# A change to a kernel

A Trainium2 kernel in raw Bass. Each change is traced through the code before it is run; then its result is given, and at the end why.

## The inputs

From the reference program:

~~~python
kernel_name = 'mk_recurrent_d2_jaxref_r8_3aef9d'
~~~

The reference program's inputs, by name, type and shape:

~~~text
L0_attn_hidden_states: float32 [8, 512, 128]
L0_attn_W_q: float32 [128, 128]
L0_attn_W_k: float32 [128, 128]
L0_attn_W_v: float32 [128, 128]
L0_attn_W_b: float32 [128, 4]
L0_attn_conv_w_q: float32 [128, 4]
L0_attn_conv_w_k: float32 [128, 4]
L0_attn_conv_w_v: float32 [128, 4]
L0_attn_fir_short_w: float32 [4, 32, 3]
L0_attn_fir_long_w: float32 [4, 32, 31]
L0_attn_W_fuse1: float32 [512, 256]
L0_attn_b_fuse1: float32 [256]
L0_attn_W_fuse2: float32 [256, 16]
L0_attn_b_fuse2: float32 [16]
L0_attn_others_log_tau: float32 [4]
L0_attn_norm_w: float32 [32]
L0_attn_W_o: float32 [128, 128]
L0_ffn_gate_w: float32 [128, 8]
L0_ffn_gate_b: float32 [8]
L0_ffn_w1: float32 [8, 128, 512]
L0_ffn_b1: float32 [8, 512]
L0_ffn_w2: float32 [8, 512, 128]
L0_ffn_b2: float32 [8, 128]
L0_ffn_ws1: float32 [128, 512]
L0_ffn_bs1: float32 [512]
L0_ffn_ws2: float32 [512, 128]
L0_ffn_bs2: float32 [128]
L1_attn_Wq: float32 [128, 128]
L1_attn_bq: float32 [128]
L1_attn_Wk: float32 [128, 128]
L1_attn_bk: float32 [128]
L1_ffn_bn_gamma: float32 [128]
L1_ffn_bn_beta: float32 [128]
L1_ffn_w_q: float32 [2048, 128]
L1_ffn_keys_p: float32 [8, 32, 2, 128]
L1_ffn_down: float32 [8192, 128]
L1_ffn_up: float32 [8192, 128]
~~~

## The kernel

This version passes the check below. Parts that the changes do not touch are left out, as marked.

~~~python
from contextlib import ExitStack
import numpy as np
import concourse.bass as bass
from concourse import mybir
F32 = mybir.dt.float32
U32 = mybir.dt.uint32
I32 = mybir.dt.int32
ALU = mybir.AluOpType
ACT = mybir.ActivationFunctionType
AX = mybir.AxisListType
NB, L, D = 8, 512, 128
TOK = NB * L
P = 128
TPB = L // P
NT = TOK // P
H, DK = 4, 32
C = 32
NCH = L // C
ITEMS = NB * NCH
PADV = 30
VW = PADV + L
E, HID = 8, 512
NX = E + 1
MB = HID // P
MT = 2
TT = MT * P
NTL = (2 * TOK + E * (TT - 1)) // TT
# ... lines 28 to 30 left out
NTB = 23
# ... lines 32 to 38 left out
def shape_constants():
# ... lines 40 to 42 left out
    parts = [
# ... lines 44 to 53 left out
        np.broadcast_to(np.repeat(np.arange(NTL), E)[None, :], (P, NTL * E)),
# ... lines 55 to 60 left out
NROUTE = O_TILE + NTL * E
# ... lines 62 to 66 left out
def gated_two_layer_kernel(nc, a, out):
    ctx = ExitStack()
    with ctx:
# ... lines 70 to 77 left out
        stats = sb("stats", [P, NT, 6])
        mean = sb("mean", [P, NT])
        rstd = sb("rstd", [P, NT])
        lntmp = sb("lntmp", [P, 3, NT])
# ... lines 82 to 88 left out
        acc = sb("acc", [P, NT, D])
        bnc_t = sb("bnc", [P, 4])
        scal = sb("scal", [P, 4 * NT + H])
        eb1 = sb("eb1", [P, EWN, MB])
        eb2_t = sb("eb2", [1, EWN * D])
        slot = ctx.enter_context(nc.sbuf_tensor("slot", [P, 2 * NT], U32))
        eid = ctx.enter_context(nc.sbuf_tensor("eid", [P, NTL], I32))
        RA = sb("RA", [P, NT * D])
# ... lines 97 to 99 left out
        RW = sb("RW", [P, 2 * NX * HID])
# ... lines 101 to 105 left out
        gl = sb("gl", [P, NT, E])
        banks = ctx.enter_context(nc.psum_tensor("bank", [P, 8 * 512], F32))
        pb = [banks[:, i * 512:(i + 1) * 512] for i in range(8)]
# ... lines 109 to 124 left out
        ws1 = RW[:, 0:HID]
        ws2 = RW[:, HID:2 * HID].rearrange("p (m d) -> p m d", m=MB)
        hS = RH[:, 0:MB * L].rearrange("p (m l) -> p m l", m=MB)
        xn = RW[:, 4096:8192].rearrange("p (t d) -> p t d", d=D)
        rc = RW[:, 8192:8192 + NROUTE]
        assert 8192 + NROUTE <= 2 * NX * HID
        ew1 = RW[:, 4096:6144].rearrange("p (k n) -> p k n", k=EWN)
        ew2 = RW[:, 6144:8192].rearrange("p (k m d) -> p k m d", k=EWN, m=MB)
# ... lines 133 to 141 left out
        xs_d = nc.dram_tensor("xs_d", (NTL * TT, D), F32, kind="Internal").ap()
        ys_d = nc.dram_tensor("ys_d", (NTL * TT, D), F32, kind="Internal").ap()
        s = {}
        def S(name):
            if name not in s:
                s[name] = sem(name)
            return s[name]
# ... lines 149 to 153 left out
        def h_slot(j):
            return j % 2 if j < NTB else 0
# ... lines 156 to 168 left out
        beta_sb = acc[0:H, :, :].rearrange("p t d -> p (t d)")
        rank = pb[7][:, :].rearrange("p (s t e) -> p s t e", s=2, t=NT)
        RZ = NT // 2
        run = [RA[:, k:k + (RZ + NT) * E].rearrange("p (t e) -> p t e", e=E) for k in (512, 896)]
        place = RA[:, 1280:1536].rearrange("p (t e) -> p t e", e=E)
        rtmp = RA[:, 1536:1536 + NTL * E]
        rsum = RA[:, 2048:2048 + 256]
        CW = 3 + L
        pads = RF[:, 0:6 * CW].rearrange("p (r s l) -> p r s l", r=2, s=3)
        cacc = RF[:, 6 * CW:6 * CW + 6 * L].rearrange("p (r s l) -> p r s l", r=2, s=3)
        rn = RW[:, 3072:4096]
        sq = RW[:, 1024:3072].rearrange("p (r l) -> p r l", r=2)
        KX = RP[:, 0:2 * L].rearrange("p (r n c) -> p r n c", r=2, n=4)
        kv_in = [x.rearrange("p (s n c) -> p s n c", s=2, n=NCH)
                 for x in (RA[:, 6 * L:8 * L], RF[:, 6 * CW + 6 * L:6 * CW + 8 * L])]
        kt = RT[:, :].rearrange("p (r n c) -> p r n c", r=2, n=NCH)
        cst = RA[:, 0:2 * NCH * 3 * C].rearrange("p (r n s c) -> p r n s c", r=2, n=NCH, s=3)
        blocks4 = blocks.rearrange("p (h c) -> p h c", h=H)
        vtok = vT[:, :, PADV:VW]
        tw = scal[:, 0:4 * NT].rearrange("p (n t) -> p n t", n=4)
        itau = scal[:, 4 * NT:4 * NT + H]
        SW = NB * P
# ... lines 191 to 197 stand in the diff
        U4 = RS[:, 0:NB * C].rearrange("p (b c) -> p b c", b=NB)
        S4 = RS[:, NB * C:2 * NB * C].rearrange("p (b c) -> p b c", b=NB)
        kq5 = RK[:, :].rearrange("p (b n s c) -> p b n s c", b=NB, n=NCH, s=2)
        zero = RS[:, 2 * NB * C:]
        hidT = RH[:, 0:4 * L].rearrange("p (r m l) -> p r m l", r=2, m=2)
        lg = RH[:, 4 * L:5 * L].rearrange("p (t h c) -> p t h c", t=NT, h=H)
        PG = RH[:, 5 * L:6 * L].rearrange("p (t c h) -> p t c h", t=NT, c=4)
        TH = TPB * H
        others = RH[:, 6 * L:6 * L + 3 * TH].rearrange("p (t h c) -> p t h c", h=H, c=3)
        osum, pval, pscale = (RH[:, 6 * L + k * TH:6 * L + (k + 1) * TH].rearrange("p (t h) -> p t h", h=H)
                              for k in (3, 4, 5))
        FG = 11
        Pst = RW[:, 0:8 * L].rearrange("p (r q c d) -> p r q c d", r=2, q=TPB, c=4)
        mC = RW[:, 8 * L:12 * L].rearrange("p (c l) -> p c l", c=4)
        oT = RW[:, 12 * L:14 * L].rearrange("p (r l) -> p r l", r=2)
        sqo = RW[:, 14 * L:15 * L]
        rr = RW[:, 15 * L:16 * L]
        oN = RW[:, 16 * L:17 * L]
        xr = RW[:, 17 * L:18 * L].rearrange("p (q d) -> p q d", q=TPB)
        sgt = RP[:, 0:L].rearrange("p (q d) -> p q d", q=TPB)
        CONVC = 2 * 12
        ACCC = 2 * TPB
        FIRS = [("s", 0), ("l", 0), ("s", 1), ("l", 1), ("s", 2)] + [("l", k) for k in range(2, 31)]
# ... lines 221 to 226 stand in the diff
            with eng.Fori(1, NB // 2) as pair:
                for r in range(2):
                    body(pair * 2 + r, r, True, True, True, True)
            body(NB, 0, False, True, True, False)
            body(NB + 1, 1, False, False, True, False)
        HP = 2
        diag = RA[:, :].rearrange("p (h x) -> p h x", h=H)[:, :, 0:C * C:C + 1]
        def substitute(eng, hs, done, prod_at, k0):
            n_h = hs.stop - hs.start
            rows_of = att[:, hs]
            scale = beta_it[:, hs, :]
            eng.tensor_tensor(rows_of, rows_of, scale.unsqueeze(2).to_broadcast([P, n_h, C, C]),
                              ALU.mult).then_inc(done, 1)
            for j in range(1, C - 1):
                n = C - 1 - j
                prod = prod_at[:, 0:n_h * j * n].rearrange("p (h k i) -> p h k i", h=n_h, k=j)
                eng.wait_ge(done, k0 + 2 * j - 1)
                eng.tensor_tensor(prod, rows_of[:, :, j, j + 1:C].unsqueeze(2).to_broadcast([P, n_h, j, n]),
                                  rows_of[:, :, 0:j, j].unsqueeze(3).to_broadcast([P, n_h, j, n]),
                                  ALU.mult).then_inc(done, 1)
# ... lines 247 to 293 left out
        qk = RW[:, 0:2048].rearrange("p (r s l) -> p r s l", r=2, s=2)
        Pr = RW[:, 2048:3072].rearrange("p (r l) -> p r l", r=2)
        PT = RW[:, 3072:4096].rearrange("p (r n s) -> p r n s", r=2, n=TPB)
        xsum = RW[:, 5120:6144].rearrange("p (b d) -> p b d", b=NB)
        atmp = RW[:, 4352:4608].rearrange("p (r d) -> p r d", r=2)
        ac = RW[:, 4608:4640].rearrange("p (r n) -> p r n", r=TPB)
# ... lines 300 to 303 left out
        Z = RW[:, 0:PH * NE].rearrange("p (k e) -> p k e", k=PH)
        SG = banks[:, 4 * 512:8 * 512].rearrange("p (k e) -> p k e", k=RING)
        sim = RW[:, 8192:9216].rearrange("p (r h s k) -> p r h s k", r=2, h=PH, s=2)
# ... lines 307 to 315 left out
        def exists(b, q, ahead):
            return not isinstance(b, int) or b * TPB + q + ahead < NT
# ... lines 318 to 330 left out
        def final(b):
            return isinstance(b, int) and b == NB - 1
        def sync_layer1(sp):
            with sp.Fori(0, NB) as b:
                sp.wait_ge(S("y_done"), b + 1)
                sp.dma_start(out_d[bass.ds(b, 1)].squeeze(0), acc[:, bass.ds(b * TPB, TPB), :]).then_inc(S("out_done"), 16)
            sp.wait_ge(S("out_done"), 16 * NB)
        def pool_layer1(pool):
# ... lines 339 to 351 left out
            with pool.Fori(0, NB) as b:
                bt = bass.ds(b * TPB, TPB)
                pool.wait_ge(S("y_mul"), b + 1)
                pool.tensor_tensor(acc[:, bt, :], acc[:, bt, :], s1[:, bt, :], ALU.add).then_inc(S("y_done"), 1)
        def tensor_layer1(pe):
# ... lines 357 to 417 left out
            pe.wait_ge(S("at_o"), NT + CREDIT)
            def scores_of(b, q, r):
# ... lines 420 to 422 left out
                if not (isinstance(b, int) and t < 3):
# ... lines 424 to 430 left out
            def output_of(b, q):
# ... lines 432 to 434 left out
                pe.wait_ge(S("sm_ready"), min(t + 4, NT + 1) if isinstance(b, int) else t + 4)
                pe.wait_ge(S("a_ready"), min(2 * t + (EB + 4), NB * EB + 2) if isinstance(b, int) else 2 * t + (EB + 4))
# ... lines 437 to 469 left out
        def scalar_layer1(act):
# ... lines 471 to 478 left out
            act.wait_ge(S("sc_o"), NCH + CREDIT)
# ... lines 480 to 524 left out
            act.wait_ge(S("at_o"), NT + CREDIT)
            def scores_in(b, q, r):
                t = b * TPB + q
                if not (isinstance(b, int) and t < 2):
# ... lines 529 to 560 left out
            act.wait_ge(S("o2_done"), NT + 1)
            def gate_out(b):
                ob = o2[:, bass.ds(b * TPB, TPB), :]
                act.activation(ob, ob, ACT.Silu).then_inc(S("g2_ready"), 1)
# ... lines 565 to 567 left out
        def vector_layer1(dve):
# ... lines 569 to 572 left out
            moments(dve, acc, ("ln2_v", "ln2_var", "ln2_std", "ln2_done"), [])
            def renormed(b, r):
                dve.wait_ge(S("x2_copied"), b + 1)
                for q in range(TPB):
                    op = normed(dve, xst[:, r, q, :], acc, b * TPB + q)
# ... lines 578 to 675 left out
        def _(sp):
            for k in range(4):
                sp.dma_start(x_in[:, k * (NT // 4):(k + 1) * (NT // 4), :],
# ... lines 679 to 694 left out
            sp.dma_start(xs_d.rearrange("(p k r) d -> p k (r d)", p=P, r=6),
                         RS[:, 0:6 * D].unsqueeze(1).to_broadcast([P, NTL * TT // (6 * P), 6 * D])).then_inc(S("xs_zero"), 16)
# ... lines 697 to 714 left out
            def tile_next(j):
                if j + EWN < NTL:
                    sp.wait_ge(S("ye_mm"), j + 1)
                    expert_of(j + EWN)
                    weights_in(j + EWN)
                if j + EWN < NTL:
                    sp.wait_ge(S("xt_mm"), j + 1)
                    sp.wait_ge(S(f"ld_xg{j % 2}"), 16 * ((j + 2) // 2 + 1))
                    rows_in(j + EWN)
                sp.wait_ge(S("ye_ready"), j + 1)
                sp.dma_start(ys_d[j * TT:(j + 1) * TT].rearrange("(q p) d -> p q d", p=P), yE[:, j % 2]).then_inc(S(f"ys_out{j % 2}"), 16)
            def chunk_out(b):
# ... lines 727 to 729 left out
                sp.dma_start(gram_d[b * NCH:(b + 1) * NCH].rearrange("n h j i -> (h j) n i"),
                             cst[:, r, :, 0, :]).then_inc(S(f"cst_out{r}"), 16)
                sp.dma_start(lv_d[:, b * NCH:(b + 1) * NCH], cst[:, r, :, 1:3, :]).then_inc(S(f"cst_out{r}"), 16)
            for b in range(NB):
                if b == NB - 1:
                    sp.wait_ge(S("route"), ROUTED)
                    sp.wait_ge(S("scattered"), 16 * 2 * NT)
# ... lines 737 to 740 left out
                        expert_of(j)
                        weights_in(j)
                chunk_out(b)
            for r in range(2):
                sp.wait_ge(S(f"cst_out{r}"), 16 * NB + 32)
            sp.wait_ge(S("k_turned"), NB + CREDIT)
            sp.dma_start(att[:, :, :, :], gram_d).then_inc(S("ld_att"), 16)
            for j in range(NTB):
                tile_next(j)
            sp.wait_ge(S("inv_out"), 16)
            sp.wait_ge(S("scan_zero"), 3)
            inv_n = inv_d.rearrange("(b n) h j i -> n h j b i", b=NB)
            lv_n = lv_d.rearrange("p (b n) s c -> p b n s c", b=NB)
            def chunk_in(n, r):
                sp.wait_ge(S("sc_u"), n + 1)
                for h in range(H):
                    sp.dma_start(Gb[r][h * C:(h + 1) * C, :, h * C:(h + 1) * C],
                                 inv_n[n, h]).then_inc(S(f"ld_g{r}"), 16)
                sp.wait_ge(S("sc_o"), n + 1)
                sp.dma_start(lv[:, r], lv_n[:, :, n]).then_inc(S(f"ld_lv{r}"), 16)
            chunk_in(0, 0)
            chunk_in(1, 1)
            for n in range(NCH):
                if NTB + n < NTL:
                    tile_next(NTB + n)
# ... lines 766 to 772 stand in the diff
            sync_layer1(sp)
        @block.gpsimd
        def _(pool):
            pool.memset(pads[:, 0, :, 0:3], 0.0).then_inc(S("zeros"), 1)
            pool.memset(pads[:, 1, :, 0:3], 0.0).then_inc(S("zeros"), 1)
            pool.memset(vT[:, :, 0:PADV], 0.0).then_inc(S("zeros"), 1)
            pool.memset(RS[:, :], 0.0).then_inc(S("zeros"), 1)
            pool.wait_ge(S("ld_const"), 80)
            pool.wait_ge(S("route"), ROUTED)
            pool.wait_ge(S("xs_zero"), 16)
            def scatter(n):
                t, k = n // 2, n % 2
                pool.indirect_dma_start(xs_d, bass.IndirectOffsetOnAxis(ap=slot[:, k * NT + t:k * NT + t + 1], axis=0),
                                        xn[:, t, :], None).then_inc(S("scattered"), 16)
            for n in range(SCAT0):
                scatter(n)
            for b in range(NB):
                for q in range(TPB):
                    pool.wait_ge(S("nrm_done"), b + 1 + CREDIT)
                    pool.wait_ge(S("gram_mm"), b * TPB + (q + 1))
                    pool.tensor_tensor(
                        KX[:, q % 2].rearrange("p n (h c) -> p n h c", h=H),
                        kq[:, b * NCH + q * 4:b * NCH + q * 4 + 4, 0, :].unsqueeze(2).to_broadcast([P, 4, H, C]),
                        blocks4.unsqueeze(1).to_broadcast([P, 4, H, C]), ALU.mult).then_inc(S("kx_ready"), 1)
                    n = SCAT0 + 2 * (b * TPB + q)
                    for m in range(n, min(n + 2, 2 * NT)):
                        scatter(m)
            pool.wait_ge(S("ld_att"), 16)
            pool.wait_ge(S("beta_in"), 16)
            substitute(pool, slice(0, HP), S("subst"), RP[:, 0:HP * 256], 0)
            pool.wait_ge(S("inv_ready"), 2)
            pool.dma_start(inv_d, att[:, :, :, :]).then_inc(S("inv_out"), 16)
            pool.wait_ge(S("gram_a"), NB + CREDIT)
            pool.memset(Gb[0], 0.0).then_inc(S("scan_zero"), 1)
            pool.memset(Gb[1], 0.0).then_inc(S("scan_zero"), 1)
            pool.memset(zero, 0.0).then_inc(S("scan_zero"), 1)
            def keys_spread(n):
                pool.wait_ge(S("sc_s"), n + 1)
                pool.tensor_tensor(
                    Kb[:, n % 2].rearrange("p b (h c) -> p b h c", h=H),
# ... lines 813 to 830 stand in the diff
                pool.wait_ge(S("fz_n"), b + 1)
                pool.tensor_tensor(mC[:, 0], mC[:, 0], mC[:, 1], ALU.add).then_inc(S("fz_add"), 1)
                pool.tensor_tensor(mC[:, 2], mC[:, 2], mC[:, 3], ALU.add).then_inc(S("fz_add"), 1)
                pool.wait_ge(S("fz_add"), 3 * b + 2 + 3)
                pool.tensor_tensor(oT[:, r], mC[:, 0], mC[:, 2], ALU.add).then_inc(S("fz_add"), 1)
            with pool.Fori(0, NB // 2) as pair:
                b0 = pair * 2
                for r in range(2):
                    fuse_sum(b0 + r, r)
            pool_layer1(pool)
        @block.tensor
        def _(pe):
            for n in ("xn_turned", "gate_mm", "gram_mm", "fl_mm", "fp_mm", "sc_u", "sc_s", "sc_o"):
                pe.sem_inc(S(n), CREDIT)
            for n in ("ya_mm", "fz_ms", "fz_wo"):
                pe.sem_inc(S(n), 1)
            pe.sem_inc(S("nrm_half"), 2 * CREDIT)
            pe.wait_ge(S("ld_const"), 80)
            for b0 in range(0, NB, 2):
                for r in range(2):
# ... lines 851 to 878 left out
            def products(b, r, q):
# ... lines 880 to 883 left out
                for i in range(4):
                    mm = pe.matmul(bank[:, i, 0:2 * C], KX[:, q % 2, i, :],
                                   kq[:, bass.ds(b * NCH + (q * 4 + i), 1), :, :].rearrange("p n s c -> p (n s c)"),
# ... lines 887 to 902 left out
            def body(b, r, conv_on, norm_on, products_on, experts_on):
# ... lines 904 to 913 left out
                if isinstance(b, int) and b == 0:
                    pe.wait_ge(S("top_all"), 1)
                    pe.matmul(pb[7][:, 0:NT * E], rc[:, 0:P], top[:, 3, 0:NT * E], start=True, stop=True)
                    pe.matmul(pb[7][:, NT * E:2 * NT * E], ones, top[:, 3, 0:NT * E], start=True,
                              stop=True).then_inc(S("rank_mm"), 1)
                if norm_on:
                    if isinstance(b, int) and b == 1:
# ... lines 921 to 937 left out
            def rows_turn(j, bank):
                pe.wait_ge(S(f"ld_xg{j % 2}"), 16 * (j // 2 + 1))
                if j >= 1:
                    pe.wait_ge(S("xt_ready"), j)
                    if j >= NTB:
                        pe.wait_ge(S("ye_ready"), j)
                for q in range(MT):
                    mm = pe.transpose(bank[:, q * P:(q + 1) * P], xg[:, j % EWN, q, :], ident)
                mm.then_inc(S("xt_mm"), 1)
            def tile_hidden(j, b0):
                pe.wait_ge(S(f"ld_ew{j % EWN}"), 64 * (j // EWN + 1))
                pe.wait_ge(S("xt_ready"), j + 1)
                for m in range(MB):
                    if j >= 1:
                        ahead = 2 if j < NTB else 1
                        if j >= ahead:
                            pe.wait_ge(S("he_ready"), (j - ahead) * MB + 2 * (m // 2) + 2)
                    pe.matmul(pb[b0 + m // 2][:, (m % 2) * TT:(m % 2 + 1) * TT],
                              ew1[:, j % EWN, m * P:(m + 1) * P], xgT[:, j % 2, :],
                              start=True, stop=True).then_inc(S("he_mm"), 1)
            def tile_out(j, bank):
                pe.wait_ge(S("he_ready"), (j + 1) * MB)
                if j >= 1:
                    pe.wait_ge(S("ye_ready"), j)
                for q in range(MT):
                    y = bank[:, q * P:(q + 1) * P]
                    pe.matmul(y, ones[0:1, :], eb2[:, j % EWN, :], start=True, stop=False)
                    for m in range(MB):
                        mm = pe.matmul(y, hE[:, h_slot(j), m, q * P:(q + 1) * P], ew2[:, j % EWN, m, :],
                                       start=False, stop=(m == MB - 1))
                mm.then_inc(S("ye_mm"), 1)
            rows_turn(0, pb[6])
            for j in range(NTB):
                if j + 1 < NTB:
                    rows_turn(j + 1, pb[6])
                tile_hidden(j, 2 * (j % 2))
                if j > 0:
                    tile_out(j - 1, pb[4])
            tile_out(NTB - 1, pb[4])
            pe.wait_ge(S("he_ready"), MB * NTB)
            pe.wait_ge(S("xt_ready"), NTB)
            pe.wait_ge(S("ye_ready"), NTB)
# ... lines 980 to 982 left out
            def step_w(n, r):
                pe.wait_ge(S("sc_k"), n + 1)
                pe.wait_ge(S(f"ld_g{r}"), 64 * (n // 2 + 1))
                pe.wait_ge(S("sc_wn"), n + 1)
                for b in range(NB):
                    mm = pe.matmul(pb[2 + b // 4][:, (b % 4) * P:(b % 4 + 1) * P], Kb[:, r, b, :], Gb[r][:, b, :],
                                   start=True, stop=True)
                mm.then_inc(S("sc_w"), 1)
            def step_u(n, r):
                pe.wait_ge(S(f"ld_lv{r}"), 16 * (n // 2 + 1))
                pe.wait_ge(S("sc_u4"), n + 1)
                for b in range(NB):
                    if b == 0:
                        pe.wait_ge(S("sc_wn"), n + 2)
                        pe.wait_ge(S("sc_s4"), n + 1)
                    o = pb[6][:, b * C:(b + 1) * C]
                    pe.matmul(o, Gb[r][:, b, :], lv[:, r, b, 1, :], start=True, stop=False)
                    mm = pe.matmul(o, Wn[:, b, :], S4[:, b, :], start=False, stop=True)
                mm.then_inc(S("sc_u"), 1)
            def step_s(n, r):
                pe.wait_ge(S("sc_u4"), n + 2)
                for b in range(NB):
                    mm = pe.matmul(pb[7][:, b * C:(b + 1) * C], Kb[:, r, b, :], U4[:, b, :],
                                   start=False, stop=False, skip_group_check=True)
                mm.then_inc(S("sc_s"), 1)
            def step_o(n, r):
                pe.wait_ge(S("sc_ub"), n + 2)
                pe.wait_ge(S("sc_sb"), n + 1)
                pe.wait_ge(S("sc_oe"), n + CREDIT)
                for b in range(NB):
                    o = pb[4][:, b * C:(b + 1) * C]
                    pe.matmul(o, Sb[:, b, :], kq5[:, b, n, 1, :],
                              start=True, stop=False)
# ... lines 1016 to 1036 stand in the diff
                        dT[:, bass.ds(b, 1), :].squeeze(1)]
                for k in range(4):
                    mm = pe.matmul(pb[m][:, :], wf1[:, k, m * P:(m + 1) * P], srcs[k], start=(k == 0), stop=(k == 3))
                mm.then_inc(S("fh_mm"), 1)
            def fuse_logits(b, r):
                pe.wait_ge(S("fh_ready"), 2 * b + 2 + CREDIT)
                pe.wait_ge(S("fl_done"), b + 1)
                for q in range(TPB):
                    for m in range(2):
                        mm = pe.matmul(pb[2][:, q * 16:(q + 1) * 16], hidT[:, r, m, q * P:(q + 1) * P],
                                       wf2[:, m, :], start=(m == 0), stop=(m == 1))
                mm.then_inc(S("fl_mm"), 1)
            def path_weights(b, r):
                pe.wait_ge(S("fp_ready"), b + 1)
                pe.wait_ge(S("fz_mul"), 4 * b + 1)
                for c in range(4):
                    for q in range(TPB):
                        mm = pe.transpose(pb[3 + c][:, q * P:(q + 1) * P], Pst[:, r, q, c, :], ident)
                mm.then_inc(S("fp_mm"), 1)
            def mean_square(b):
# ... lines 1057 to 1079 left out
            pe.wait_ge(S("sc_s4"), NCH + 1)
# ... lines 1081 to 1083 left out
        def _(act):
# ... lines 1085 to 1121 left out
            def shared_back(b, r):
                act.wait_ge(S("ya_mm"), b + 2)
                act.wait_ge(S("beta_out"), 16)
                act.activation(acc[:, bass.ds(b * TPB, TPB), :].rearrange("p q d -> p (q d)"), pb[4][:, :],
# ... lines 1126 to 1132 left out
            def conv_out(b, r):
                act.wait_ge(S("conv_tap"), 12 * (b + 1) + CONVC)
                items = bass.ds(b * NCH, NCH)
                v3 = [cacc[:, r, k, :].rearrange("p (n c) -> p n c", n=NCH) for k in range(2)]
                act.activation(kq[:, items, 1, :], v3[0], ACT.Silu)
                act.activation(kq[:, items, 0, :], v3[1], ACT.Silu)
                act.activation(vtok[:, bass.ds(b, 1), :].squeeze(1), cacc[:, r, 2, :],
                               ACT.Silu).then_inc(S("silu_done"), 1)
# ... lines 1141 to 1149 left out
            def kv_copy(b, r):
# ... lines 1151 to 1153 left out
                act.activation(kv_in[r][:, 0], kq[:, bass.ds(b * NCH, NCH), 0, :], ACT.Copy)
                act.activation(kv_in[r][:, 1].rearrange("p n c -> p (n c)"), vtok[:, bass.ds(b, 1), :].squeeze(1),
                               ACT.Copy).then_inc(S("kv_in"), 1)
            def keys_back(b, r):
# ... lines 1158 to 1160 left out
                act.activation(kq[:, bass.ds(b * NCH, NCH), 0, :], kt[:, r], ACT.Copy).then_inc(S("gram_a"), 1)
            def body(b, r, conv_on, norm_on, products_on, experts_on):
# ... lines 1163 to 1166 left out
                if isinstance(b, int) and b == 0:
                    act.wait_ge(S("topk"), 7)
                    act.activation(tw[:, 2, :], tw[:, 2, :], ACT.Exp).then_inc(S("top_e"), 1)
# ... lines 1170 to 1180 left out
            def rows_back(j, bank):
                act.wait_ge(S("xt_mm"), j + 1)
                if j >= 2:
                    act.wait_ge(S("he_mm"), (j - 1) * MB)
                act.activation(xgT[:, j % 2, :], bank[:, 0:TT], ACT.Copy).then_inc(S("xt_ready"), 1)
            def tile_hidden(j, b0):
                if j >= NTB:
                    act.wait_ge(S("ye_mm"), j)
                elif j >= 2:
                    act.wait_ge(S("ye_mm"), j - 1)
                for m in range(MB):
                    act.wait_ge(S("he_mm"), j * MB + 2 * (m // 2) + 2)
                    act.activation(hE[:, h_slot(j), m, :], pb[b0 + m // 2][:, (m % 2) * TT:(m % 2 + 1) * TT],
                                   ACT.Gelu, bias=eb1[:, j % EWN, m:m + 1]).then_inc(S("he_ready"), 1)
            def tile_back(j, bank):
                act.wait_ge(S("ye_mm"), j + 1)
                if j >= 2:
                    act.wait_ge(S(f"ys_out{j % 2}"), 16 * (j // 2))
                act.activation(yE[:, j % 2].rearrange("p q d -> p (q d)"), bank[:, 0:TT],
                               ACT.Copy).then_inc(S("ye_ready"), 1)
            act.wait_ge(S("ya_mm"), NB + 1)
            rows_back(0, pb[6])
            for j in range(NTB):
                if j + 1 < NTB:
                    rows_back(j + 1, pb[6])
                tile_hidden(j, 2 * (j % 2))
                if j > 0:
                    tile_back(j - 1, pb[4])
            tile_back(NTB - 1, pb[4])
            def weights_back(n):
                act.wait_ge(S("sc_w"), n + 1)
                act.wait_ge(S("sc_u"), n + CREDIT)
                for k in range(2):
# ... lines 1214 to 1242 stand in the diff
                act.wait_ge(S("fh_mm"), 2 * b + (m + 1))
                if m == 0:
                    act.wait_ge(S("fl_mm"), b + 1)
                act.activation(hidT[:, r, m, :], pb[m][:, :], ACT.Gelu, bias=col("bf1", m)).then_inc(S("fh_ready"), 1)
            def exponentials(b):
                act.wait_ge(S("fg"), b * FG + 3)
                act.activation(others, others, ACT.Exp).then_inc(S("fg_e"), 1)
                act.activation(pval, lg[:, bass.ds(b * TPB, TPB), :, 3], ACT.Exp, scale=-1.0).then_inc(S("fg_e"), 1)
            def path_spread(b, r):
                act.wait_ge(S("pg_ready"), b + 1)
                act.wait_ge(S("fp_mm"), b + 1)
                act.activation(
                    Pst[:, r].rearrange("p q c (h d) -> p (q c h) d", h=H),
                    PG[:, bass.ds(b * TPB, TPB)].rearrange("p t c h -> p (t c h)").unsqueeze(2).to_broadcast([P, 64, DK]),
                    ACT.Copy).then_inc(S("fp_ready"), 1)
            def squares(b, r):
                act.wait_ge(S("fz_add"), 3 * (b + 1) + 3)
                act.wait_ge(S("fz_ms"), b + 1)
                act.activation(sqo, oT[:, r], ACT.Square).then_inc(S("fz_sq"), 1)
            def root(b):
                act.wait_ge(S("fz_ms"), b + 2)
                act.wait_ge(S("fz_n"), b + 2)
                act.activation(rr, pb[7][:, :], ACT.Sqrt, scale=1.0 / DK, bias=eps5).then_inc(S("fz_rt"), 1)
            def body(b, r, gate, paths_on, out_on, _):
                if paths_on:
                    exponentials(b - 1)
                if out_on:
                    squares(b - 2, r)
                if gate:
                    fuse_gelu(b, r, 0)
                if out_on:
                    root(b - 2)
                if paths_on:
# ... lines 1276 to 1281 stand in the diff
        def _(dve):
            dve.sem_inc(S("gl_done"), CREDIT)
            dve.sem_inc(S("conv_tap"), CONVC)
            dve.sem_inc(S("nrm_done"), CREDIT)
            dve.sem_inc(S("gram_v"), TPB)
            dve.sem_inc(S("v_turned"), TPB)
            dve.sem_inc(S("k_turned"), CREDIT)
            dve.sem_inc(S("cst_out0"), 32)
            dve.sem_inc(S("cst_out1"), 32)
            dve.sem_inc(S("sc_ub"), 1)
            dve.sem_inc(S("fl_done"), 1)
            dve.sem_inc(S("fz_n"), CREDIT)
            dve.sem_inc(S("fz_add"), 3)
            dve.sem_inc(S("fz_sg"), 1)
            dve.sem_inc(S("x1_done"), 1)
            dve.sem_inc(S("fz_mul"), 1)
            moments(dve, x_in, ("ln_v", "ln_var", "ln_std", "ln_done"), [f"ld_x{k}" for k in range(4)])
            dve.wait_ge(S("xn_turned"), CREDIT)
            with dve.Fori(0, NB) as b:
                for q in range(TPB):
# ... lines 1302 to 1314 left out
            bc = [P, NT, E]
            io = iota_e.unsqueeze(1).to_broadcast(bc)
            t8 = [top[:, k, 0:NT * E].rearrange("p (t e) -> p t e", e=E) for k in range(4)]
            m1, m2, df, i1 = (tw[:, k, :] for k in range(4))
# ... lines 1319 to 1379 left out
            def route():
# ... lines 1381 to 1385 left out
                tile_no = rc[:, O_TILE:O_TILE + NTL * E].rearrange("p (j e) -> p j e", e=E)
                cnt = run[0][:, RZ + NT - 1, :]
                over = rtmp[:, 0:E * NTH].rearrange("p (e k) -> p e k", e=E)
                under = rtmp[:, 0:E * E].rearrange("p (e k) -> p e k", e=E)
                past = rtmp[:, 0:NTL * E].rearrange("p (j e) -> p j e", e=E)
                tiles_of, first_tile, end_tile, first_row = (rsum[:, k * E:(k + 1) * E] for k in range(4))
                tile_of = rsum[:, 4 * E:4 * E + NTL]
                spots = rsum[:, 128:128 + 2 * NT].rearrange("p (k t) -> p k t", k=2)
# ... lines 1394 to 1398 left out
                for k in range(5):
                    d = 1 << k
                    src, dst = run[1 - k % 2], run[k % 2]
                    dve.tensor_tensor(dst[:, RZ:, :], src[:, RZ:, :], src[:, RZ - d:RZ + NT - d, :], ALU.add).then_inc(S("route"), 1)
# ... lines 1403 to 1417 left out
                dve.tensor_tensor(past, tile_no, end_tile.unsqueeze(1).to_broadcast([P, NTL, E]), ALU.is_ge).then_inc(S("route"), 1)
                dve.tensor_tensor(place, place, first_row.unsqueeze(1).to_broadcast([P, NT, E]), ALU.add).then_inc(S("route"), 1)
# ... lines 1420 to 1424 left out
                for k in range(2):
                    chosen = rtmp[:, 0:NT * E].rearrange("p (t e) -> p t e", e=E)
                    dve.wait_ge(S("route"), rt)
                    dve.tensor_tensor(chosen, top[:, 2 * k, 0:NT * E].rearrange("p (t e) -> p t e", e=E), place,
# ... lines 1429 to 1435 left out
            def body(b, r, conv_on, norm_on, products_on, experts_on):
                if conv_on:
                    taps(b, r)
                if isinstance(b, int) and b == 0:
# ... lines 1440 to 1485 left out
            def spread(dst, src):
                return dve.tensor_tensor(dst.rearrange("p b (h c) -> p b h c", h=H),
                                         src.unsqueeze(2).to_broadcast([P, NB, H, C]),
                                         blocks4.unsqueeze(1).to_broadcast([P, NB, H, C]), ALU.mult)
            def add_taps(n, first, count):
                b, half = n % NB, n // NB
                dst = firl[:, b, :]
                for j in range(first, first + count):
                    if j > 0:
                        dve.wait_ge(S("fir"), FA * NB + n * FB + j)
                    elif half:
                        dve.wait_ge(S("fir"), FA * NB + (n - NB + 1) * FB)
                    k = FIRS[FA + half * FB + j][1]
                    dve.scalar_tensor_tensor(dst, vT[:, b, k:k + L], col("fl", k), dst,
                                             ALU.mult, ALU.add).then_inc(S("fir"), 1)
            def mix(n):
                dve.wait_ge(S(f"y_back{n % 4}"), 64 * (n // 4 + 1))
                for k in range(2):
                    for q in range(2):
# ... lines 1505 to 1511 stand in the diff
                    dve.wait_ge(S("sc_s4"), n + 1)
                    dve.wait_ge(S("sc_o"), n + CREDIT)
                    spread(Sb, S4).then_inc(S("sc_sb"), 1)
                add_taps(n, 0, 4)
                dve.wait_ge(S("sc_u4"), n + 2)
                spread(Ub, U4).then_inc(S("sc_ub"), 1)
                add_taps(n, 4, FB - 4)
            dve.wait_ge(S("fir"), FA * NB)
            dve.wait_ge(S("topk"), 14)
# ... lines 1521 to 1528 stand in the diff
                tiles = bass.ds(b * TPB, TPB)
                dve.wait_ge(S("fl_mm"), b + 1 + CREDIT)
                dve.tensor_tensor(lg[:, tiles].rearrange("p t h c -> p t (h c)"),
                                  pb[2][:, 0:64].rearrange("p (q n) -> p q n", q=TPB),
                                  rows[:, 0:16].unsqueeze(1).to_broadcast([P, TPB, 16]),
                                  ALU.add).then_inc(S("fl_done"), 1)
                dve.wait_ge(S("fl_done"), b + 2)
                dve.tensor_tensor(others, lg[:, tiles, :, 0:3],
                                  itau.unsqueeze(1).unsqueeze(3).to_broadcast(b3), ALU.mult).then_inc(S("fg"), 1)
                dve.wait_ge(S("fg"), b * FG + 1)
                dve.tensor_reduce(osum, others, AX.X, ALU.max).then_inc(S("fg"), 1)
                dve.wait_ge(S("fg"), b * FG + 2)
                dve.tensor_tensor(others, others, osum.unsqueeze(3).to_broadcast(b3), ALU.subtract).then_inc(S("fg"), 1)
            def gate_weights(b):
                tiles = bass.ds(b * TPB, TPB)
                dve.wait_ge(S("fg_e"), 2 * b + 2)
                dve.tensor_reduce(osum, others, AX.X, ALU.add).then_inc(S("fg"), 1)
                dve.tensor_scalar(pval, pval, 1.0, None, ALU.add).then_inc(S("fg"), 1)
                dve.wait_ge(S("fg"), b * FG + 5)
                dve.reciprocal(osum, osum).then_inc(S("fg"), 1)
# ... lines 1549 to 1574 left out
            def gated_residual(b):
                dve.wait_ge(S("fz_wo"), b + 2)
                dve.wait_ge(S("x1_done"), b + 1)
                ga = acc[:, bass.ds(b * TPB, TPB), :]
                dve.tensor_tensor(sgt, pb[7][:, :].rearrange("p (q d) -> p q d", q=TPB), ga,
                                  ALU.mult).then_inc(S("fz_sg"), 1)
                dve.wait_ge(S("fz_sg"), b + 2)
                dve.wait_ge(S("ld_xr"), (b + 1) * 16)
                dve.tensor_tensor(ga, sgt, xr, ALU.add).then_inc(S("x1_done"), 1)
                dve.wait_ge(S("x1_done"), b + 2)
                for q in range(TPB):
                    op = dve.bn_stats(stats[:, bass.ds(b * TPB + q, 1), :].squeeze(1),
                                      acc[:, bass.ds(b * TPB + q, 1), :].squeeze(1))
                op.then_inc(S("ln2_v"), 1)
            def body(b, r, gate, paths_on, out_on, _):
                if paths_on:
                    gate_weights(b - 1)
                if out_on:
                    rms_norm(b - 2, r)
                if paths_on:
                    weigh(b - 1)
# ... lines 1596 to 1604 stand in the diff
    import concourse.bacc as bacc
    from concourse.bass_utils import run_bass_kernel_spmd
    g = {k: np.asarray(v) for k, v in inputs.items()}
    A, F, A1, F1 = "L0_attn_", "L0_ffn_", "L1_attn_", "L1_ffn_"
    b1 = np.concatenate([g[F + "b1"], g[F + "bs1"][None]], 0)
    small = np.concatenate([
        g[A + "conv_w_q"], g[A + "conv_w_k"], g[A + "conv_w_v"],
        g[A + "fir_short_w"].reshape(P, 3), g[A + "fir_long_w"].reshape(P, 31),
        g[A + "b_fuse1"].reshape(2, P).T, np.tile(g[A + "norm_w"], H)[:, None],
        b1.reshape(NX * MB, P).T, g[A1 + "bq"][:, None], g[A1 + "bk"][:, None],
        g[F1 + "bn_gamma"][:, None], g[F1 + "bn_beta"][:, None]], 1)
    laid = {
        "x": g[A + "hidden_states"].reshape(TOK, D), "con": shape_constants(), "small": small,
        "bf2": g[A + "b_fuse2"], "tau": g[A + "others_log_tau"], "gb": g[F + "gate_b"],
        "Wq": g[A + "W_q"], "Wk": g[A + "W_k"], "Wv": g[A + "W_v"], "Wb": g[A + "W_b"], "gw": g[F + "gate_w"],
        "Wo": g[A + "W_o"], "Wf1": g[A + "W_fuse1"], "Wf2": g[A + "W_fuse2"],
        "b2": g[F + "b2"], "bs2": g[F + "bs2"][None], "w1": g[F + "w1"], "ws1": g[F + "ws1"],
        "w2": g[F + "w2"], "ws2": g[F + "ws2"],
        "aWq": g[A1 + "Wq"].T, "aWk": g[A1 + "Wk"].T,
        "wqk": g[F1 + "w_q"].reshape(2, PH, P, D).transpose(2, 0, 1, 3),
# ... lines 1625 to 1634 left out
~~~

## The check

Each version is built for the chip and then run in the instruction-level simulator with its race detector on. The run must end, and the outputs must be finite and agree with the reference within bounds. A version can fail by a data race, a semaphore race, a deadlock, NaN or inf, wrong values, a read of memory that it has not written, or a refusal by the build. The simulator fills memory that was never written with NaN and refuses most reads of bytes that still belong to an earlier tile. The race detector takes semaphore waits and drains, with what follows from them, as order. Queue order serves between TensorE's matmuls and transposes, except in the row-tile case below; on another engine it does not order a compute instruction's write after an earlier compute instruction's read, whatever the distance. It also counts as data races, when nothing orders them, two engines on one PSUM bank and 32-partition quadrant, reads included; two matmuls from different row tiles of one tiling mode into one bank and quadrant; and two Pool instructions in which different Q7 cores both read or both write the same 16 partitions, the cores being counted from each operand's start partition. A wait on an engine's compute instruction covers its earlier compute instructions. Most reads of SBUF or PSUM bytes last written under another tensor's name are refused, padding included.

## Change 1, to the kernel above

~~~diff
--- before.py
+++ after.py
@@ -191,7 +191,7 @@
         Wn = RW[:, 0:SW].rearrange("p (b c) -> p b c", b=NB)
         Kb = RW[:, SW:3 * SW].rearrange("p (r b c) -> p r b c", r=2, b=NB)
         Ub = RW[:, 3 * SW:4 * SW].rearrange("p (b c) -> p b c", b=NB)
-        yg = RW[:, 4 * SW:6 * SW].rearrange("p (s q k d) -> p s q k d", s=4, q=2, k=2)
+        yg = RW[:, 4 * SW:8 * SW].rearrange("p (s q k d) -> p s q k d", s=8, q=2, k=2)
         Gb = [x.rearrange("p (b c) -> p b c", b=NB) for x in (RT[:, :], RW[:, 8 * SW:9 * SW])]
         lv = RH[:, 1024:2048].rearrange("p (r b s c) -> p r b s c", r=2, b=NB, s=2)
         Sb = RP[:, 0:SW].rearrange("p (b c) -> p b c", b=NB)
@@ -221,6 +221,7 @@
         FB = 13
         FA = len(FIRS) - FB * NCH // NB
         EARLY = 3
+        LATE = 13
         def over_stages(eng, body):
             body(0, 0, True, False, False, True)
             body(1, 1, True, True, False, True)
@@ -766,7 +767,6 @@
                 if n + 2 < NCH:
                     chunk_in(n + 2, n % 2)
             sp.wait_ge(S("sc_o"), NCH + CREDIT)
-            sp.wait_ge(S("mixed"), 2 * NT)
             with sp.Fori(0, NB) as b:
                 sp.wait_ge(S("x1_done"), b + 1)
                 sp.dma_start(xr, x_d[bass.ds(b, 1)].squeeze(0)).then_inc(S("ld_xr"), 16)
@@ -813,18 +813,22 @@
                     kq5[:, :, n:n + 1, 0, :].to_broadcast([P, NB, H, C]),
                     blocks4.unsqueeze(1).to_broadcast([P, NB, H, C]), ALU.mult).then_inc(S("sc_k"), 1)
             def gathers(n):
-                if n >= 4:
-                    pool.wait_ge(S("mixed"), 4 * (n - 3))
+                if n >= 8:
+                    pool.wait_ge(S("mixed"), 4 * (n - 7))
                 for q in range(2):
                     for k in range(2):
                         col_ = k * NT + 2 * n + q
-                        pool.indirect_dma_start(yg[:, n % 4, q, k, :], None, ys_d,
+                        pool.indirect_dma_start(yg[:, n % 8, q, k, :], None, ys_d,
                                                 bass.IndirectOffsetOnAxis(ap=slot[:, col_:col_ + 1], axis=0)).then_inc(S(f"y_back{n % 4}"), 16)
             for n in range(NCH):
                 keys_spread(n)
-            pool.wait_ge(S("ys_out0"), 16 * ((NTL + 1) // 2))
-            pool.wait_ge(S("ys_out1"), 16 * (NTL // 2))
-            for n in range(NCH):
+                if n == LATE:
+                    pool.wait_ge(S("ys_out0"), 16 * ((NTL + 1) // 2))
+                    pool.wait_ge(S("ys_out1"), 16 * (NTL // 2))
+                if n >= LATE:
+                    gathers(2 * (n - LATE))
+                    gathers(2 * (n - LATE) + 1)
+            for n in range(2 * (NCH - LATE), NCH):
                 gathers(n)
             def fuse_sum(b, r):
                 pool.wait_ge(S("fz_mul"), 4 * (b + 1) + 1)
@@ -1016,21 +1020,26 @@
                     mm = pe.matmul(o, Ub[:, b, :], lv[:, r, b, 0, :], start=False, stop=True)
                 mm.then_inc(S("sc_o"), 1)
             step_w(0, 0)
+            def tile_part(k):
+                j = NTB + k // 3
+                if j < NTL:
+                    if k % 3 == 0:
+                        rows_turn(j, pb[5])
+                    elif k % 3 == 1:
+                        tile_hidden(j, 0)
+                    else:
+                        tile_out(j, pb[5])
             for n in range(NCH):
-                r, j = n % 2, NTB + n
-                if j < NTL:
-                    rows_turn(j, pb[5])
-                step_u(n, r)
-                if j < NTL:
-                    tile_hidden(j, 0)
+                step_u(n, n % 2)
+                tile_part(4 * n)
                 if n + 1 < NCH:
-                    step_w(n + 1, 1 - r)
-                step_s(n, r)
-                if j < NTL:
-                    tile_out(j, pb[5])
-                step_o(n, r)
+                    step_w(n + 1, 1 - n % 2)
+                tile_part(4 * n + 1)
+                step_s(n, n % 2)
+                tile_part(4 * n + 2)
+                step_o(n, n % 2)
+                tile_part(4 * n + 3)
             pe.wait_ge(S("sc_oe"), NCH + CREDIT)
-            pe.wait_ge(S("mixed"), 2 * NT)
             def fuse_hidden(b, m):
                 pe.wait_ge(S("fh_ready"), 2 * b + (m + 1))
                 srcs = [xT[:, seq(b)], firs[:, bass.ds(b, 1), :].squeeze(1), firl[:, bass.ds(b, 1), :].squeeze(1),
@@ -1214,29 +1223,33 @@
                     op = act.activation(Wn[:, 4 * k:4 * k + 4, :].rearrange("p b c -> p (b c)"), pb[2 + k][:, :],
                                         ACT.Copy, scale=-1.0)
                 op.then_inc(S("sc_wn"), 1)
+            def tile_part(k):
+                j = NTB + k // 3
+                if j < NTL:
+                    if k % 3 == 0:
+                        rows_back(j, pb[5])
+                    elif k % 3 == 1:
+                        tile_hidden(j, 0)
+                    else:
+                        tile_back(j, pb[5])
             weights_back(0)
             for n in range(NCH):
-                j = NTB + n
-                if j < NTL:
-                    rows_back(j, pb[5])
                 act.wait_ge(S("sc_u"), n + 1 + CREDIT)
                 act.wait_ge(S("sc_s"), n + CREDIT)
                 act.wait_ge(S("sc_ub"), n + 1)
                 act.activation(U4.rearrange("p b c -> p (b c)"), pb[6][:, 0:NB * C], ACT.Copy).then_inc(S("sc_u4"), 1)
-                if j < NTL:
-                    tile_hidden(j, 0)
+                tile_part(4 * n)
                 if n + 1 < NCH:
                     weights_back(n + 1)
+                tile_part(4 * n + 1)
                 act.wait_ge(S("sc_s"), n + 1 + CREDIT)
                 act.wait_ge(S("sc_sb"), n + 1)
                 act.activation(S4.rearrange("p b c -> p (b c)"), pb[7][:, 0:NB * C], ACT.Copy).then_inc(S("sc_s4"), 1)
-                if j < NTL:
-                    tile_back(j, pb[5])
+                tile_part(4 * n + 2)
                 act.wait_ge(S("sc_o"), n + 1 + CREDIT)
                 act.activation(dT[:, :, n * C:(n + 1) * C], pb[4][:, 0:NB * C].rearrange("p (b c) -> p b c", b=NB),
                                ACT.Copy).then_inc(S("sc_oe"), 1)
-            act.wait_ge(S("mixed"), 2 * NT)
-            act.activation(acc[:, :, :], acc[:, :, :], ACT.Silu).then_inc(S("g_ready"), 1)
+                tile_part(4 * n + 3)
             act.wait_ge(S("sc_sb"), NCH)
             act.activation(itau, rows[:, 16:20], ACT.Exp, scale=-1.0).then_inc(S("itau"), 1)
             def fuse_gelu(b, r, m):
@@ -1276,6 +1289,9 @@
                     path_spread(b - 1, 1 - r)
                 if gate:
                     fuse_gelu(b, r, 1)
+                if isinstance(b, int) and b == 1:
+                    act.wait_ge(S("mixed"), 2 * NT)
+                    act.activation(acc[:, :, :], acc[:, :, :], ACT.Silu).then_inc(S("g_ready"), 1)
             over_stages(act, body)
             scalar_layer1(act)
         @block.vector
@@ -1505,7 +1521,7 @@
                         t = 2 * n + q
                         if k == 1:
                             dve.wait_ge(S("mixed"), 4 * n + q + 1)
-                        dve.scalar_tensor_tensor(acc[:, t, :], yg[:, n % 4, q, k, :], tw[:, k, t:t + 1], acc[:, t, :],
+                        dve.scalar_tensor_tensor(acc[:, t, :], yg[:, n % 8, q, k, :], tw[:, k, t:t + 1], acc[:, t, :],
                                                  ALU.mult, ALU.add).then_inc(S("mixed"), 1)
             def step(n):
                 if n > 0:
@@ -1521,8 +1537,11 @@
             dve.wait_ge(S("ya_out"), NB + CREDIT)
             for n in range(NCH):
                 step(n)
-            for n in range(NCH):
-                mix(n)
+                if n >= LATE:
+                    for k in range(4 * (n - LATE), 4 * (n - LATE) + 4):
+                        mix(k)
+            for k in range(4 * (NCH - LATE), NCH):
+                mix(k)
             paths = [firs, firl, dT, vtok]
             b3 = [P, TPB, H, 3]
             def gate_logits(b):
@@ -1596,9 +1615,9 @@
                 if gate:
                     gate_logits(b)
                 if out_on:
+                    dve.wait_ge(S("g_ready"), 1)
                     gated_residual(b - 2)
             dve.wait_ge(S("itau"), 1)
-            dve.wait_ge(S("g_ready"), 1)
             over_stages(dve, body)
             vector_layer1(dve)
 def kernel(**inputs):
~~~

### Trace

1. The hunks, in order.
- `yg` grows from `4*SW:6*SW` (4 slots) to `4*SW:8*SW` (8 slots), which is RW columns 4096:8192.
- `LATE = 13` is new.
- SP and PE lose `wait_ge(S("mixed"), 2 * NT)`.
- Pool: `gathers` reuses slots mod 8 and waits for `mixed` from n = 8, but still signals `y_back{n % 4}`. The `ys_out0/1` waits move inside the `keys_spread` loop, after `keys_spread(13)`.
- PE and ACT: the last expert tiles become parts, four per chunk and three per tile, on banks 0, 1 and 5.
- ACT: the Silu of `acc` and its `mixed` wait move into body b = 1.
- DVE: `mix` reads `yg[n % 8]`, four mixes follow each of steps 13 to 15, and the `g_ready` wait moves to just before `gated_residual`.

2. Constants. TOK = 4096, TT = 256, so NTL = (8192 + 8·255)//256 = 10232//256 = 39. NTB = 23 leaves tiles 23..38, which is 16 tiles, and NCH = 16. SW = 1024. `ew1` has 2048 columns as EWN × 512, so EWN = 4.
CREDIT is on a left-out line. `chunk_in(0, 0)` waits `sc_o >= 1` before it loads `lv`, and `step_u(0)`, which needs that load, precedes `step_o(0)` on PE, so CREDIT is at least 1. `lv[:, r]` has two slots, and `chunk_in(n)` must wait until `step_o(n-2)`, increment number n-1, has read the slot. `sc_o >= n+1` gives that only if CREDIT is at most 2. It is likely 2.

3. `yg` bytes. Columns 4096:8192 cover `ew1` and `ew2`. Do gathers overwrite weights still being read? They follow both full `ys_out` counts, hence every `ye_mm`, so the weights are dead. `Gb[1]` begins at 8192 and is not touched. Closed.

4. Tile parts. Parts run k = 0..47, the last at n = 11 (4·11+3). PE at n = 0: `step_u(0)`, rows 23, `step_w(1)`, hidden 23, `step_s(0)`, out 23, `step_o(0)`, rows 24. ACT at n = 0: U4, rows back 23, `weights_back(1)`, hidden 23, S4, back 23, dT, rows back 24. The orders match, and each `ye_ready` or `xt_ready` wait of PE names an ACT part placed before anything that needs a later PE step. Banks 0, 1 and 5 are apart from 2, 3, 4, 6 and 7.

5. Can the faster tiles outrun SP? Rows of tile 23+i are loaded in `tile_next(19+i)`, SP iteration i-4, after `chunk_in(i-3)`, which waits for `step_o(i-5)`. PE wants them at chunk 3i//4. For i = 8 this is `step_o(3)` against chunk 6. For i = 15 it is `step_o(10)` against chunk 11. Both are already past.

6. Do chunks arrive in time? `step_w(n+1)` needs SP iteration n-1, hence tile 22+n stored, whose last part is 3n-1. PE has issued part 4n by then. At n = 8 that is 23 against 32. No stall comes from here.

7. The moved Pool wait. After `keys_spread(13)` Pool runs `pool.wait_ge(S("ys_out0"), 16 * ((NTL + 1) // 2))`, which is 320, and `ys_out1` at 304. Even tiles 0..38 number 20, so 320 needs the store of tile 38. Odd tiles 1..37 number 19, so 304 needs tile 37. When does SP issue the store of tile 38? It stands in `tile_next(38)`, called as `tile_next(NTB + n)` at n = 15. The parts finish at chunk 11 on PE, but the stores keep one tile per SP iteration.

8. What stands before SP iteration 15? Iteration 13 runs `chunk_in(15, 1)`, with `sp.wait_ge(S("sc_o"), n + 1)`, which is 16. With 2 credited this needs 14 completions, through `step_o(13)`. Iterations 14 and 15 issue no chunk, but both follow this wait, and tiles 37 and 38 are stored in exactly these iterations.

9. What does `step_o(13)` need? PE in iteration 13 issues `step_u(13)`, then `step_w(14)`, then `step_s(13)` and `step_o(13)`. `step_w(14)` begins `pe.wait_ge(S("sc_k"), n + 1)`, 15. The only printed increments are one per `keys_spread`, and PE's credit list does not name `sc_k`. After `keys_spread(13)` it is 14. The fifteenth comes from `keys_spread(14)`, which Pool issues only after the wait of step 7.

10. The cycle is therefore: Pool waits for the stores of tiles 37 and 38; SP waits for `step_o(13)`; PE waits for `keys_spread(14)`; Pool stands before it. Could another path break it? The stores are issued only by `tile_next` on SP in program order, and PE's stream is fixed. In the earlier text `keys_spread(14)` and `keys_spread(15)` came before the `ys_out` waits. The cycle is new and holds for every timing.

11. Is anything before it failing? At n = 12, `step_w(13)` needs `sc_k >= 14`, which is reached, so the run arrives at the stall. DVE finishes step 12 without a gather. In step 13 it can still reach `mix(0)` once `sc_u4` reaches 15, and waits there for `y_back0`.

12. `y_back` sharing. Gather 4 signals `y_back0` with no wait for mix 0, while `mix(0)` waits `y_back0 >= 64`. Gathers 0 and 4 could both be in flight, and the Trainium skill's page on DMA (Bandwidth & Descriptors) warns that two DMAs in flight on one semaphore let a wait pass before the first has landed. Pool's `keys_spread(15)` waits only for `step_s(13)`, which needs DVE's step 12, not mix 0. This is a second fault, a semaphore race, but no gather is ever issued because of step 10.

13. Removed waits. SP writes `xr` at 8704:9216, outside `yg`. PE's fusion touches no `acc`, and of `yg`'s columns only `sqo`. The Silu at b = 1 follows `mixed` at 64, and DVE's first `gated_residual`, at b = 2, waits `g_ready`. DVE completes all mixes before `over_stages`. `mC`, `oT`, `sqo` and `rr` overlap `yg` and are filled through the `fz` chain, parts of which are left out; its start on DVE is after the mixes.

14. Weighing. The cycle of Pool, SP and PE at chunk 13 is certain and comes before the first gather, so it precedes the `y_back` race. The forecast is a deadlock.

Verdict before the run: it deadlocks (chance of passing: 3 in 100).

### Result

The version deadlocked.

~~~text
DeadlockException: Deadlock detected!
simulate(): machine quiescent with 11 timeline(s) still parked — deadlock:
  Core 0: SP waits for PE, PE waits for ACT, ACT waits for SP.
  The program has branches, so an instruction said to be still to come may never run.
  Core 0: SP is stuck at I-1445 (DMACopy, kernel.py:761): sc_o (Sem134) is 12 and must be >= 13. PE I-4760 (Matmult, kernel.py:1020) would add 1, but comes 18 instructions after I-4740, where PE is stuck; 5 more instructions would add to it.
  Core 0: PE is stuck at I-4740 (Matmult, kernel.py:949): ye_ready (Sem127) is 36 and must be >= 37. ACT I-8754 (Activation, kernel.py:1208) would add 1, but ACT is stuck at it; 2 more instructions would add to it.
  Core 0: ACT is stuck at I-8754 (Activation, kernel.py:1208): ys_out0 (Sem128) is 272 and must be >= 288. SP I-1478 (DMACopy, kernel.py:726) would add 16, but comes 13 instructions after I-1445, where SP is stuck; 2 more instructions would add to it.
  Core 0: PL is stuck at I-2005 (TensorTensor, kernel.py:811): sc_s (Sem148) is 13 and must be >= 14. PE I-4827 (Matmult, kernel.py:1009) would add 1, but comes 72 instructions after I-4740, where PE is stuck; 4 more instructions would add t
~~~

## Trying a fix

SP's `chunk_in(12)` needs `sc_o` 13; 12 is two credits plus `step_o(0)` to `step_o(9)`. PE is at `rows_turn(37)`, part 42, before `step_o(10)`, wanting `ye_ready` 37. ACT's `tile_back(36)`, part 41, wants `ys_out0` 288; 272 covers even tiles to 32, and SP stores tile 34 only in iteration 11, behind `chunk_in(12)`. The three-parts-per-tile schedule on PE and ACT set this off, since SP kept one tile per chunk. Pool's line is cut; it only follows. SP must store at the same rate, which also stores tile 38 before `chunk_in(14)` and opens the Pool cycle of step 10. Slowing the parts would abandon the change. Step 12's `y_back` race needs gather n to wait for gather n-4, which takes no further semaphore.

~~~diff
--- before.py
+++ after.py
@@ -763,6 +763,6 @@
             chunk_in(1, 1)
             for n in range(NCH):
-                if NTB + n < NTL:
-                    tile_next(NTB + n)
+                for j in range(NTB + 4 * n // 3, min(NTB + 4 * (n + 1) // 3, NTL)):
+                    tile_next(j)
                 if n + 2 < NCH:
                     chunk_in(n + 2, n % 2)
@@ -814,4 +814,6 @@
                     blocks4.unsqueeze(1).to_broadcast([P, NB, H, C]), ALU.mult).then_inc(S("sc_k"), 1)
             def gathers(n):
+                if n >= 4:
+                    pool.wait_ge(S(f"y_back{n % 4}"), 64 * (n // 4))
                 if n >= 8:
                     pool.wait_ge(S("mixed"), 4 * (n - 7))
~~~

SP iteration n now waits for parts up to 4n+3 at most, none of which needs chunk n+2. The last two stores come in iteration 11, so Pool's full `ys_out` counts no longer need `keys_spread(14)`. Gather n signals only after the 64 * (n // 4) increments that `mix(n - 4)` counts, so that wait cannot pass early. No semaphore is added. The left-out lines of the fusion, no longer behind `mixed`, are the remaining risk; a pass is likely. Chance of passing: 84 in 100.

The patched version passed the check.

The run confirms that the patched version ends without a deadlock or a reported race; it was not run on a chip. The SP hunk cures the fault and keeps the faster tile parts. The Pool hunk keeps eight slots but gives up some overlap: gather n is not issued until gather n-4 has landed. No run tested either hunk alone, so the need for the Pool hunk rests on the code.

## Why change 1 failed

The deciding rule, a wait placed before the work it depends on, comes from the code and message. Before the change PE, ACT and SP each took one late tile per chunk, so the store that frees a slot of `yE` never stood behind a chunk that waited for the tile being written back. A chip would hang too: the Trainium skill's page on debugging hangs lists an unsatisfiable set of semaphore waits as a cause.

For the second fault, a wait for a count of equal DMA increments, as `mix` makes on `y_back` here, is safe from a later increment only if that increment is ordered after the wait or after the increments it counted. The old four-slot gathers had the first order, through `mixed`.

The trace in hindsight. Right outcome, wrong first cause: steps 7 to 10 name a Pool cycle at chunk 13, real by the code (not run), but the run stops in chunk 10. Step 7 did see SP's one tile per iteration.
Step 4, "placed before anything that needs a later PE step": `tile_back(36)` needs, through SP, `step_o(10)`, later than `rows_turn(37)`. The two slots of `yE` were never tested.
Step 6 holds for the `step_w` wait it tests, but PE's lead over SP (23 against 32) is what outruns `yE`.
Step 7, "The parts finish at chunk 11", and step 11, "the run arrives at the stall": PE stops at part 42 of 0 to 47.
Step 14, "at chunk 13 is certain": never reached.
Step 12, "because of step 10": no gather is issued, but the reason is that Pool waits in `keys_spread(13)` for `step_s(11)`, behind the stall in chunk 10.
Step 12's `y_back` race is real by the code, but no run showed it; the patched version orders gather n after gather n-4 and passes. CREDIT = 2 fits the printed `sc_o`.

To carry over. When work on two engines is repacked to a faster rate, check every double-buffer release that passes through a third engine's unchanged queue, and compute for each tile what that queue waits on before the release.
